# A change to a kernel

A Trainium2 kernel in raw Bass. Each change is traced through the code before it is run; then its result is given, and at the end why.

## The inputs

From the reference program:

~~~python
kernel_name = 'mk_decoder_preln_d4_seqx_r4_181b19'
~~~

The reference program's inputs, by name, type and shape:

~~~text
x: float32 [2, 512, 256]
ctx_1024: float32 [2, 1024, 256]
fside_BxSxS2_0: float32 [2, 512, 1024]
mask_BxS2_if1: int32 [2, 1024]
mask_BxSxS2_ik1: int32 [2, 512, 1024]
L0_attn_ln1_w: float32 [256]
L0_attn_ln1_b: float32 [256]
L0_attn_conv_w: float32 [256, 1, 4]
L0_attn_conv_b: float32 [256]
L0_attn_qk_w: float32 [256, 256]
L0_attn_v_w: float32 [256, 256]
L0_attn_g_w: float32 [256, 256]
L0_attn_g_b: float32 [256]
L0_attn_o_w: float32 [256, 256]
L0_attn_onorm_w: float32 [256]
L0_attn_onorm_b: float32 [256]
L0_attn_gamma_attn: float32 [16, 1, 1]
L0_attn_ln2_w: float32 [256]
L0_attn_ln2_b: float32 [256]
L0_attn_gate_w: float32 [1024, 256]
L0_attn_up_w: float32 [1024, 256]
L0_attn_down_w: float32 [256, 1024]
L0_attn_gamma1: float32 [256]
L0_attn_gamma2: float32 [256]
L0_ffn_A: float32 [6, 100, 16]
L0_ffn_B: float32 [6, 16, 256]
L0_ffn_w_gate: float32 [256, 6]
L0_ffn_wt_w: float32 [256, 256]
L0_ffn_wt_b: float32 [256]
L0_ffn_wd_w: float32 [256, 256]
L0_ffn_wd_b: float32 [256]
L0_ffn_scale: float32 [1]
L1_attn_time_mix_k: float32 [256]
L1_attn_time_mix_v: float32 [256]
L1_attn_time_mix_r: float32 [256]
L1_attn_W_k: float32 [256, 256]
L1_attn_W_v: float32 [256, 256]
L1_attn_W_r: float32 [256, 256]
L1_attn_W_o: float32 [256, 256]
L1_attn_time_decay: float32 [256]
L1_attn_time_first: float32 [256]
L1_xattn_W0: float32 [256, 256]
L1_xattn_W1: float32 [256, 256]
L1_ffn_w1: float32 [1024, 256]
L1_ffn_b1: float32 [1024]
L1_ffn_w2: float32 [256, 1024]
L1_ffn_b2: float32 [256]
L2_attn_w_qkv: float32 [3072, 256]
L2_attn_w_proj: float32 [256, 1024]
L2_attn_b_proj: float32 [256]
L2_xattn_wq_k: float32 [256, 256]
L2_xattn_wq_b: float32 [256]
L2_xattn_wk_k: float32 [256, 256]
L2_xattn_wk_b: float32 [256]
L2_xattn_wv_k: float32 [256, 256]
L2_xattn_wv_b: float32 [256]
L2_xattn_wo_k: float32 [256, 256]
L2_xattn_wo_b: float32 [256]
L2_ffn_Win: float32 [256, 64]
L2_ffn_bin_: float32 [64]
L2_ffn_W1: float32 [64, 16]
L2_ffn_b1: float32 [64, 16]
L2_ffn_W2: float32 [64, 16]
L2_ffn_b2: float32 [64]
L2_ffn_Wout: float32 [64, 256]
L2_ffn_bout: float32 [256]
L3_attn_W_attn: float32 [256, 768]
L3_attn_b_attn: float32 [768]
L3_attn_W_proj: float32 [256, 256]
L3_attn_b_proj: float32 [256]
L3_attn_temperature: float32 [1]
L3_xattn_Wq: float32 [1024, 256]
L3_xattn_bq: float32 [1024]
L3_xattn_Wk: float32 [1024, 256]
L3_xattn_bk: float32 [1024]
L3_xattn_Wv: float32 [1024, 256]
L3_xattn_bv: float32 [1024]
L3_xattn_Wo: float32 [256, 1024]
L3_xattn_bo: float32 [256]
L3_ffn_W1: float32 [1024, 256]
L3_ffn_b1: float32 [1024]
L3_ffn_W2: float32 [256, 1024]
L3_ffn_b2: float32 [256]
~~~

## The kernel

This version passes the check below. Parts that the changes do not touch are left out, as marked.

~~~python
from contextlib import ExitStack
import concourse.bass as bass
import concourse.mybir as mybir
import numpy as np
from concourse.alu_op_type import AluOpType as OP
ACT = mybir.ActivationFunctionType
AX = mybir.AxisListType
F32 = mybir.dt.float32
BF16 = mybir.dt.bfloat16
I32 = mybir.dt.int32
I16 = mybir.dt.int16
F32R = mybir.dt.float32r
B, S, D, S2 = 2, 512, 256, 1024
NT = B * S
P = 128
K = 1024
DC = D // P
FF = 1024
FC = FF // P
H = 16
E_, L_, R_ = 6, 100, 16
LN_EPS = 1e-5
BIG = 1e30
# ... lines 24 to 49 left out
MHA = {
# ... lines 51 to 57 left out
        self.sem, self.step, self.n = sem, step, 0
# ... lines 59 to 63 left out
    def up(self):
        self.line.n += self.line.step
        return self.line.sem, self.line.step
def view(t, off, *dims):
    n = int(np.prod(dims))
    ap = t[:, off:off + n]
    if len(dims) == 1:
        return ap
    names = "abcd"[:len(dims)]
    pat = "p (" + " ".join(names) + ") -> p " + " ".join(names)
    return ap.rearrange(pat, **{k: v for k, v in zip(names[1:], dims[1:])})
def half(n):
    return slice(n * S, (n + 1) * S)
class Kernel:
    LINES = dict(pe=24, dve=36, act=30, pool=16, dma=26)
    def __init__(self, nc, ctx, aps):
        self.nc, self.a = nc, aps
        self.pe, self.dve, self.act, self.pool, self.sp = nc.tensor, nc.vector, nc.scalar, nc.gpsimd, nc.sync
        self.lines = {e: [Line(ctx.enter_context(nc.semaphore(f"{e}_{i}")), 16 if e == "dma" else 1)
                          for i in range(n)] for e, n in self.LINES.items()}
        self.turn = dict.fromkeys(self.LINES, 0)
        self.stage_end = Signal(Line(ctx.enter_context(nc.semaphore("stage_end")), 1))
        self.stages = 0
        self.ahead = {}
        def sb(name, cols, dt=F32):
            return ctx.enter_context(nc.sbuf_tensor(name, [P, cols], dt))
        self.X = view(sb("resid", DC * NT), 0, DC, NT)
        self.Hn = view(sb("normed", DC * NT), 0, DC, NT)
        self.ctxK = view(sb("ctx_keys", 16 * D), 0, 16, D)
        self.ctxT = view(sb("ctx_feat", DC * B * S2), 0, DC, B * S2)
        self.WA = sb("arena_a", 8192)
        self.WB = sb("arena_b", 8192)
        self.wst = [sb("head_weights", 3 * DC * P + P + 8), sb("head_weights_2", 3 * DC * P + P + 8)]
        self.extra = sb("extra", 2048)
        self.vec = sb("vecs", NVEC)
        self.one = sb("mean_matrix", P)
        self.iden = sb("identity", P)
        self.small = sb("small", 256)
        norm = sb("norm_parts", 3 * S)
        self.sq, self.tmp = view(norm, 0, DC, S), view(norm, 2 * S, S)
        const = sb("constants", 3)
        self.eps, self.ln15, self.e9 = (const[:, j:j + 1] for j in range(3))
        self.ps = ctx.enter_context(nc.psum_tensor("ps", [P, 4096], F32))
    def signals(self, engine, n):
        lines = self.lines[engine]
        out = []
        for _ in range(n):
            out.append(Signal(lines[self.turn[engine] % len(lines)]))
            self.turn[engine] += 1
        return out
    def slot(self, i):
        return self.ps[:, i * 1024:(i + 1) * 1024]
    def bank(self, i):
        return self.ps[:, i * S:(i + 1) * S]
    def beat(self, bank, n):
        ib = self.iden[:, :].bitcast(BF16)
        for _ in range(n):
# ... lines 121 to 124 left out
        return Norm(self, self.halves(self.X), self.halves(self.Hn), [self.bank(i) for i in banks], [self.sq] * 2,
                    [self.tmp] * 2, spare=self.bank(spare))
    def col(self, name, c=0):
        return self.vec[:, VCOL[name] + c:VCOL[name] + c + 1]
# ... lines 129 to 138 left out
    def __init__(self, k, src, dst, bank, sq, tmp, w=None, b=None, put=None, spare=None):
        self.k, self.src, self.dst, self.bank, self.sq, self.tmp = k, src, dst, bank, sq, tmp
        self.w, self.b, self.put, self.spare = w, b, put, spare
        self.shared, self.early = sq[0] is sq[1], 0
# ... lines 143 to 145 left out
    def mean(self, pe, n, *ready, beats=0):
        self.k.beat(self.spare, beats)
        for w in ready:
            pe.wait_ge(*w)
        for c in range(DC):
            mm = pe.matmul(self.bank[n], self.k.one[:, :], self.src[n][:, c, :], start=c == 0, stop=c == 1)
        mm.then_inc(*self.mean_done.up())
    def centre(self, dve, n):
        dve.wait_ge(*self.mean_done(n + 1))
        for c in range(DC):
            op = dve.tensor_tensor(self.dst[n][:, c, :], self.src[n][:, c, :], self.bank[n], OP.subtract)
        op.then_inc(*self.centred.up())
    def square(self, act, n):
        act.wait_ge(*self.centred(n + 1))
        if n and self.shared:
            act.wait_ge(*self.var_done(n))
        act.activation(self.sq[n], self.dst[n], ACT.Square).then_inc(*self.squared.up())
    def var(self, pe, n, beats=0):
        self.k.beat(self.spare, beats)
        pe.wait_ge(*self.squared(n + 1))
        for c in range(DC):
            mm = pe.matmul(self.bank[n], self.k.one[:, :], self.sq[n][:, c, :], start=c == 0, stop=c == 1)
        mm.then_inc(*self.var_done.up())
    def root(self, act, n):
        act.wait_ge(*self.var_done(n + 1))
        if n and self.shared:
            act.wait_ge(*self.out(n))
        act.activation(self.tmp[n], self.bank[n], ACT.Ln, bias=self.k.eps).then_inc(*self.logged.up())
        act.wait_ge(*self.logged(n + 1))
        act.activation(self.tmp[n], self.tmp[n], ACT.Exp, scale=-0.5).then_inc(*self.rooted.up())
# ... lines 176 to 202 left out
    def open_tensor(self, pe):
        if self.early < 1:
            self.mean(pe, 0)
        self.mean(pe, 1)
        if self.early < 2:
            self.var(pe, 0, beats=5)
    def open_scalar(self, act):
        self.begin_scalar(act)
        self.square(act, 1)
    def open_vector(self, dve):
        if self.early < 1:
            self.centre(dve, 0)
        self.centre(dve, 1)
        if self.early < 2:
            self.scale(dve, 0)
def group(pe, ps, wT, src, kts, m, waits=()):
# ... lines 219 to 221 left out
        for kt in range(kts):
# ... lines 223 to 227 left out
    W = {n: view(A, i * 512, 2, 256) for i, n in enumerate(("qk", "v", "g", "o"))}
    Wg, Wu, Wd = view(A, 2048, 2, FF), view(A, 4096, 2, FF), view(A, 6144, FC, D)
    cosT, blk = view(Bt, 0, 2, S), view(Bt, 1024, P)
# ... lines 231 to 234 left out
    xc, kk, v, gate, cs, r3, sq = ([at(b, o * K, DC, S) for b in range(B)] for o in range(7))
    tmp = [at(b, 7 * K, S) for b in range(B)]
    dec, rdec = view(w, 15 * K, 2, S), view(w, 16 * K, 2, S)
    ones, gam = view(w, 17 * K, S), view(w, 17 * K + S, S)
    kr, out, ao, norm, h2 = kk, v, xc, r3, xc
    hid = [at(b, K, FC, S) for b in range(B)]
    sil = [[at(b, 6 * K + j * S, S) for j in range(2)] for b in range(B)]
    Hn = k.halves(k.Hn)
    ln1, nxt = k.ln, k.next
    if nxt:
        nxt.early = 2
    bank = lambda *i: [k.bank(j) for j in i]
# ... lines 247 to 252 left out
    k_out, k_sq, v_out, inverse, n_log, n_inv, g_out, o_out, silu = k.signals("act", 9)
    tap, decay, floored, khat, state, kr_done, decayed, memory, x2_done, hidden, resid = k.signals("dve", 11)
    padded, scalars, shifted, x_early = k.signals("pool", 4)
    GATE, UP = (2, 3), (4, 5)
    def sync(sp):
        sp.dma_start(A[:, 0:2048], a["w_l0_attn"][:, 0:2048]).then_inc(*weights_in.up())
        sp.dma_start(cosT, a["cos"].rearrange("(c p) t -> p c t", p=P)).then_inc(*cos_in.up())
        sp.dma_start(blk, a["blockdiag"]).then_inc(*cos_in.up())
        sp.dma_start(A[:, 2048:8192], a["w_l0_attn"][:, 2048:8192]).then_inc(*mlp_in.up())
        k.load_context(sp)
# ... lines 263 to 268 left out
        ln2.mean(pe, 0, ln1.out(1), beats=9)
        ln1.mean(pe, 1)
        ln2.var(pe, 0, beats=12)
        ln1.var(pe, 1)
        ln2.mean(pe, 1, ln1.out(2), beats=9)
# ... lines 274 to 316 left out
        ln4.mean(pe, 0, x2_done(1), beats=10)
        ln3.var(pe, 1)
        ln4.var(pe, 0)
        ln4.mean(pe, 1, x2_done(2), beats=8)
# ... lines 321 to 358 left out
        act.activation(rdec, rdec, ACT.Exp, scale=-1.0).then_inc(*inverse.up())
# ... lines 360 to 497 left out
    def close(dve, n):
        dve.wait_ge(*x_early(n + 1))
        for m in range(DC):
            dve.wait_ge(*downed(2 * n + m + 1))
            op = dve.scalar_tensor_tensor(out=k.X[:, m, half(n)], in0=k.bank(m), scalar=k.col("L0_attn_gamma2", m),
                                          in1=k.X[:, m, half(n)], op0=OP.mult, op1=OP.add)
        op.then_inc(*resid.up())
    def gpsimd(pool):
        pool.memset(hpad[:, :, :, 0:3], 0.0).then_inc(*padded.up())
        col = VCOL["L0_attn_gamma1"]
# ... lines 508 to 527 left out
    ln, nxt = k.ln, k.next
    if nxt:
        nxt.early = 2
    scored, mixed = k.signals("pe", 2)
    (gelu,) = k.signals("act", 1)
    (resid,) = k.signals("dve", 1)
    def sync(sp):
        l0_ffn_loads(k, sp)
        l1_attn_loads(k, sp)
# ... lines 537 to 598 left out
    (loaded,) = k.signals("dma", 1)
# ... lines 600 to 613 left out
    PT = view(w, 3 * K, E_, NT)
    prob = [view(w, 9 * K + 1024 * j, n) for j in range(2)]
# ... lines 616 to 620 left out
    ln, nxt = k.ln, k.next
    if nxt:
        nxt.early = 2
    l0_ffn_loads(k, k.sp)
    loaded = k.ahead["l0_ffn"]
    token, value, logit, turn, delta, down = k.signals("pe", 6)
    exped, turned, grown, logged = k.signals("act", 4)
    token_out, value_out, pick, weighed, z_done, bias_done, guard, resid = k.signals("dve", 8)
# ... lines 629 to 693 left out
    def close(pe, h):
        pe.wait_ge(*z_done(h + 1))
        for m in range(DC):
            for c in range(DC):
                mm = pe.matmul(k.slot(h)[:, half(m)], WD[:, c, m * P:(m + 1) * P], zb[:, c, half(h)], start=c == 0,
                               stop=c == DC - 1)
            mm.then_inc(*down.up())
# ... lines 701 to 798 left out
    def gpsimd(pool):
        for h in range(B):
            pool.wait_ge(*ln.out(h + 1))
            pool.tensor_tensor(k.X[:, :, half(h)], k.X[:, :, half(h)], k.Hn[:, :, half(h)], OP.add).then_inc(*x_early.up())
# ... lines 803 to 809 left out
    (loaded,) = k.signals("dma", 1)
# ... lines 811 to 814 left out
    W = {n: view(A, 6144 + i * 512, 2, 256) for i, n in enumerate(("k", "v", "r", "o"))}
# ... lines 816 to 818 left out
    kk, sp, sn, v, lr = at(3), at(4), at(5), at(6), at(7)
# ... lines 820 to 824 left out
    Hn = k.halves(k.Hn)
    ps = lambda i: k.ps[:, i * S:(i + 2) * S].rearrange("p (c s) -> p c s", c=DC)
    K_BANK, V_BANK, R_BANK = (0, 2), 6, 4
    ln, nxt = k.ln, k.next
    if nxt:
        nxt.early = 2
    l1_attn_loads(k, k.sp)
    loaded = k.ahead["l1_attn"]
    k_, v_, r_, o_ = k.signals("pe", 4)
    part, k_out, uk_out, v_out, r_exp, r_log, prev_exp, new_exp, old_exp, cur_exp, total_log, inverse = k.signals("act", 12)
    keep, mix, setup, peak, prev, top, old, total, fresh, state, blend, gate, y, resid = k.signals("dve", 14)
    new_diff, prev_low, cur_diff, cur_v = k.signals("dve", 4)
    def sync(sp_):
        l1_xattn_loads(k, sp_)
# ... lines 839 to 979 left out
        def close(b):
            dve.wait_ge(*o_(b + 1))
            dve.tensor_tensor(k.X[:, :, half(b)], ps(K_BANK[b]), k.X[:, :, half(b)], OP.add).then_inc(*resid.up())
# ... lines 983 to 1021 left out
        (self.done,) = k.signals("dve", 1)
    def largest(self, dve, src):
        dve.tensor_reduce(self.am, src, AX.X, OP.max, apply_absolute_value=True).then_inc(*self.done.up())
    def gpsimd(self, pool):
        pool.wait_ge(*self.done(1))
        pool.partition_all_reduce(self.al, self.am, P, bass.bass_isa.ReduceOp.max).then_inc(*self.over_all.up())
    def scale(self, dve):
        dve.wait_ge(*self.over_all(1))
        dve.tensor_scalar(self.s, self.al, 1e-6, 1.0 / 127, OP.max, OP.mult).then_inc(*self.done.up())
        dve.wait_ge(*self.done(2))
        dve.reciprocal(self.inv, self.s).then_inc(*self.done.up())
        dve.wait_ge(*self.done(3))
# ... lines 1034 to 1040 left out
    w_in, mask_in = k.ahead["l1_xattn"] = k.signals("dma", 2)
# ... lines 1042 to 1045 left out
    W = [view(Bt, 0, 2, D), view(Bt, 512, 2, D)]
# ... lines 1047 to 1049 left out
    prob = [view(w, (7 + j) * K, S2) for j in range(3)]
    PT = [view(w, (10 + j) * K, 8, P) for j in range(2)]
    out = [view(w, 12 * K + j * D, D) for j in range(2)]
    sm = view(k.small, 0, 64)
    s_psum = [k.slot(0), k.slot(1)]
    t_psum, o_psum, f_psum = [k.bank(4), k.bank(5)], k.bank(6)[:, 0:D], k.bank(7)[:, 0:D]
# ... lines 1056 to 1059 left out
    N = len(units)
    ln, nxt = k.ln, k.next
    if nxt:
        nxt.early = 1
    l1_xattn_loads(k, k.sp)
    w_in, mask_in = k.ahead["l1_xattn"]
    (ffn_in,) = k.signals("dma", 1)
    keyed, scored, turn, pv, finished = k.signals("pe", 5)
    key_out, exped, turned, put = k.signals("act", 4)
    masked, maxed, recip, added, resid = k.signals("dve", 5)
# ... lines 1070 to 1072 left out
    def sync(sp):
        sp.dma_start(A[:, 0:4096], a["w_l1_ffn"]).then_inc(*ffn_in.up())
# ... lines 1075 to 1077 left out
        for step in range(N + 3):
# ... lines 1079 to 1137 left out
        for step in range(N + 2):
# ... lines 1139 to 1174 left out
        for step in range(N + 3):
# ... lines 1176 to 1212 left out
    def close(dve, b):
        dve.wait_ge(*added(4 * (b + 2) + 4))
        dve.tensor_tensor(k.X[:, :, half(b)], k.X[:, :, half(b)], u[:, :, half(b)], OP.add).then_inc(*resid.up())
    def gpsimd(pool):
        for j in range(2):
            quant[j].gpsimd(pool)
# ... lines 1219 to 1249 left out
    def sync(sp):
        l2_attn_loads(k, sp)
# ... lines 1252 to 1355 left out
def l2_attn(k):
# ... lines 1357 to 1361 left out
    NE, NS = 3, 2
# ... lines 1363 to 1403 left out
    def sync(sp):
        for g in range(2, G):
            sp.wait_ge(*part(made(g - 2, "v")))
            sp.dma_start(weights[g % 2], a["w_L2_attn"][g][:, 0:768]).then_inc(*w_in[g % 2].up())
        sp.wait_ge(*scored(per * (G - 1)))
        sp.dma_start(wo, a["wo_L2_attn"]).then_inc(*wo_in.up())
        sp.wait_ge(*part(len(CHUNKS)))
        thin_loads(k, sp, "L2_xattn")
# ... lines 1412 to 1661 left out
def thin_heads(k, name):
# ... lines 1663 to 1673 left out
    G, NEG = view(k.WA, 0, B, 4, S2), view(k.WB, 0, B, 4, S2)
# ... lines 1675 to 1704 left out
    ORDER = [("q", 0)] + [("k", t0) for t0 in range(0, NK if grouped else S, S)] + [("q", S)] + \
# ... lines 1706 to 1724 left out
    def fetch(sp, head):
        z = head % 2
        for blk, n in ((0, 3), (3, 2), (5, 1)):
            sp.dma_start(qs[z][blk * dh:(blk + n) * dh, 0:NT],
                         scr_q[head, 0:n].rearrange("j f t -> (j f) t")).then_inc(*stack[z].up())
        sp.dma_start(ks[z][0:ROWS, 0:NK], scr_k[head].rearrange("j f t -> (j f) t")).then_inc(*stack[z].up())
        if not grouped:
            sp.dma_start(slope[z], a["slopes"][head:head + 1].partition_broadcast(P)).then_inc(*stack[z].up())
# ... lines 1733 to 1759 left out
    def tensor(pe):
# ... lines 1761 to 1789 left out
        for step in range(N + 9):
# ... lines 1791 to 1838 left out
            if grouped and 0 <= i < N and i % 4 == 3:
                h, b, _ = where(i)
# ... lines 1841 to 1862 left out
    def turn_back(pe, n):
        pe.wait_ge(*put(N // 4 - 1 + n))
        if n:
            pe.wait_ge(*fin(2))
        for m in range(DC):
            for qt in range(4):
                mm = pe.transpose(k.bank(m)[:, qt * P:(qt + 1) * P], O[:, 4 * n + qt, m * P:(m + 1) * P], k.iden[:, :])
            mm.then_inc(*finished.up())
    def close(pe, n):
        pe.wait_ge(*fin(2 * n + 2))
        for m in range(DC):
            for c in range(DC):
                mm = pe.matmul(k.bank(2 + 2 * n + m), W[3][:, c, m * P:(m + 1) * P], oT[:, c, half(n)], start=c == 0,
                               stop=c == DC - 1)
            mm.then_inc(*final.up())
    def scalar(act):
        ln.open_scalar(act)
        for x, (m, which, t0) in enumerate(CHUNKS):
            z = x % 3
            if which == "k":
# ... lines 1883 to 1885 left out
                act.activation(rest[2 * z], k.slot(x % 4)[:, 0:S], ACT.Identity,
                               bias=bqk[:, 2 + m:3 + m]).then_inc(*k_plain.up())
# ... lines 1888 to 1892 left out
        for step in range(N + 8):
# ... lines 1894 to 1902 left out
            if 0 <= i < N:
# ... lines 1904 to 1907 left out
                act.activation(p, p, ACT.Exp, scale=-1.0, bias=minmax[:, i % 8:i % 8 + 1],
                               accum_out=sums[:, i % 8:i % 8 + 1]).then_inc(*exped.up())
# ... lines 1910 to 1933 left out
    def gather(act, n):
        for m in range(DC):
            act.wait_ge(*finished(2 * n + m + 1))
            act.activation(oT[:, m, half(n)], k.bank(m), ACT.Copy).then_inc(*fin.up())
    def vector(dve):
# ... lines 1939 to 1977 left out
        for step in range(N + 10):
            i = step - 9
            if 0 <= i < N and i % 4 == 3:
                _, b, _ = where(i)
                head = i // 8
                dve.wait_ge(*folded(i // 4 + 1))
                dve.wait_ge(*inverse(i + 1))
                dve.tensor_tensor(O[:, b * 4:b * 4 + 4, head * dh:(head + 1) * dh],
                                  o_psum[1][:, 0:4 * dh].rearrange("p (q d) -> p q d", q=4),
                                  recip[:, i % 16 - 3:i % 16 + 1].unsqueeze(2).broadcast_to([P, 4, dh]),
                                  OP.mult).then_inc(*put.up())
            i = step - 3
            if 0 <= i < N:
                dve.wait_ge(*exped(i + 1))
                if i >= 16:
                    dve.wait_ge(*put(i // 4 - 3))
                dve.reciprocal(recip[:, i % 16:i % 16 + 1], sums[:, i % 8:i % 8 + 1]).then_inc(*inverse.up())
                if grouped:
                    _, b, qt = where(i)
                    n4 = keys * 5 // 8
                    dve.tensor_tensor(prob[i % NP][:, 0:n4], prob[i % NP][:, 0:n4], G[:, b, qt, 0:n4],
                                      OP.mult).then_inc(*weighed.up())
            i = step - 1
            if 0 <= i < N:
                h, b, qt = where(i)
                n = n_keys(i)
                dve.wait_ge(*scored(i + 1))
                if i >= NP:
                    dve.wait_ge(*turn(halves * (i - NP + 1)))
                if i >= 8:
                    dve.wait_ge(*exped(i - 7))
# ... lines 2009 to 2011 left out
                dve.tensor_tensor_reduce(prob[i % NP][:, 0:n], s_psum[i % NS][:, 0:n], add, -1.0, BIG * 3e8, OP.add,
                                         OP.min, minmax[:, i % 8:i % 8 + 1]).then_inc(*maxed.up())
            i = step - 4
            if 0 <= i < N and on_vector(i):
                nt = n_keys(i) // P
                dve.wait_ge(*turn(i + 1))
                if i >= 8:
                    dve.wait_ge(*pv(i // 4 - 1))
                dve.tensor_copy(PT[i // 4 % 2][:, 0:nt, i % 4 * P:(i % 4 + 1) * P],
                                t_psum[i % 2][:, 0:nt * P].rearrange("p (k t) -> p k t", t=P)).then_inc(*turned_dve.up())
# ... lines 2022 to 2026 left out
    def absorb(dve, n):
        for m in range(DC):
            dve.wait_ge(*final(2 * n + m + 1))
            op = dve.scalar_tensor_tensor(out=k.X[:, m, half(n)], in0=k.bank(2 + 2 * n + m),
                                          scalar=k.col(name + ("_wo_b" if grouped else "_b_proj"), m),
                                          in1=k.X[:, m, half(n)], op0=OP.add, op1=OP.add)
        op.then_inc(*resid.up())
    def gpsimd(pool):
        if not grouped:
            pool.memset(k.WB[:, 2 * K:6 * K], 0.0).then_inc(*cleared.up())
        for x, (m, which, t0) in enumerate(CHUNKS):
            pool.wait_ge(*rest1(x + 1))
            pool.tensor_scalar((QP if which == "q" else KP)[:, 1, m, t0:t0 + S], rest[2 * (x % 3) + 1], 1.0, 0.0,
                               OP.mult, OP.add).then_inc(*middle.up())
        if grouped:
            pool.wait_ge(*field(2))
            for i in range(N):
                _, b, qt = where(i)
                n4 = keys * 5 // 8
                pool.wait_ge(*exped(i + 1))
                pool.tensor_tensor(prob[i % NP][:, n4:], prob[i % NP][:, n4:], G[:, b, qt, n4:],
                                   OP.mult).then_inc(*weighed_pool.up())
        else:
            pool.wait_ge(*field(1))
            for head in range(H):
                z = head % 2
                pool.wait_ge(*stack[z](per_fetch * (head // 2 + 1)))
                if head >= 2:
                    pool.wait_ge(*maxed(8 * (head - 1)))
                pool.tensor_scalar(bias[z], rel, slope[z], 1.0, OP.mult, OP.mult).then_inc(*biased.up())
    sync(k.sp)
    tensor(k.pe)
    scalar(k.act)
# ... lines 2060 to 2066 stand in the diff
    if "l2_ffn" in k.ahead:
        return
    (loaded,) = k.signals("dma", 1)
    k.ahead["l2_ffn"] = loaded
    for o, n, name in ((0, 256, "win"), (256, 512, "w1"), (768, 512, "w2"), (1280, 256, "wout")):
        sp.dma_start(k.WB[:, o:o + n], k.a["l2f_" + name]).then_inc(*loaded.up())
def l2_ffn(k):
    w, Bt = k.work, k.WB
    M = 64
    win, w1, w2, wo = view(Bt, 0, 2, P), view(Bt, 256, FC // 2, P), view(Bt, 768, FC, M), view(Bt, 1280, D)
    s, g2 = ([view(w, o + n * S, S) for n in range(B)] for o in (0, K))
    hid = [view(w, (2 + 4 * n) * K, FC, S) for n in range(B)]
    gate_bank, ring, down_bank, out_bank = (0, 1), (2, 4), (6, 7), (0, 2)
    ln, nxt = k.ln, k.next
    if nxt:
        nxt.early = 1
    l2_ffn_loads(k, k.sp)
    loaded = k.ahead["l2_ffn"]
    gate, up, down, out = k.signals("pe", 4)
    gate_out, relu_act, down_out = k.signals("act", 3)
    relu_dve, resid = k.signals("dve", 2)
    def sync(sp):
        thin_loads(k, sp, "L3_attn")
# ... lines 2090 to 2118 left out
    def tensor(pe):
        ln.open_tensor(pe)
        pe.wait_ge(*loaded(4))
        enter(pe, 0)
        ln.var(pe, 1)
        rise(pe, 0)
        enter(pe, 1)
        fall(pe, 0)
        rise(pe, 1)
        leave(pe, 0)
        fall(pe, 1)
        if nxt:
            nxt.mean(pe, 0, resid(1))
        leave(pe, 1)
    def scalar(act):
        def enter(n):
            act.wait_ge(*gate(n + 1))
            act.activation(s[n], k.bank(gate_bank[n]), ACT.Identity, bias=k.col("L2_ffn_bin_")).then_inc(*gate_out.up())
        def rise(n):
            for j in range(FC // 2):
                i = n * FC // 2 + j
                act.wait_ge(*up(i + 1))
                act.activation(hid[n][:, 2 * j, :], k.bank(ring[i % 2]), ACT.Relu,
                               bias=k.col("L2_ffn_b1", 2 * j)).then_inc(*relu_act.up())
# ... lines 2143 to 2199 left out
    def gpsimd(self, pool):
        pool.wait_ge(*self.done(1))
        pool.partition_all_reduce(self.al, self.am, P, bass.bass_isa.ReduceOp.add).then_inc(*self.over_all.up())
# ... lines 2203 to 2208 left out
def l3_xattn(k):
    a, w = k.a, k.work
    nh, rows, nk, G = 2, 64, S // P, MHA["L3_xattn"]["groups"]
# ... lines 2212 to 2214 left out
    PT = [view(w, (6 + 4 * j) * K, nh, nk, S) for j in range(2)]
    weights = [x[:, 0:898] for x in k.wst]
    W = [[view(x, 256 * j, 2, P) for j in range(3)] for x in weights]
    causal, wo, oT = view(k.WB, 0, S), view(k.WB, S, G, D), view(k.WA, 0, G, NT)
    w_ffn = [k.WB[:, 2560 + 2048 * j:2560 + 2048 * (j + 1)] for j in range(2)]
    NP = 4
    spare = k.ctxK.rearrange("p k d -> p (k d)")
    prob = [spare[:, j * K:(j + 1) * K].rearrange("p (h s) -> p h s", h=nh) for j in range(NP)]
    minmax = [k.small[:, 2 * j:2 * j + 2] for j in range(4)]
    sums = [k.small[:, 8 + 2 * j:10 + 2 * j] for j in range(4)]
    recip = [k.small[:, 16 + 2 * j:18 + 2 * j] for j in range(4)]
# ... lines 2226 to 2231 left out
    CHUNKS = [(0, what, n, at) for what, n, at in (("q", 0, -6), ("k", 0, -5), ("q", 1, -4), ("k", 1, -3))]
# ... lines 2233 to 2237 left out
    chunk_at = {at: x for x, (_, _, _, at) in enumerate(CHUNKS)}
# ... lines 2239 to 2245 left out
    part, scored, turn, pv, final = k.signals("pe", 5)
    k_out, exped, turned_0, gathered = k.signals("act", 4)
    q_out, v_out, maxed, inverse, turned_1, resid = k.signals("dve", 6)
    (weighed,) = k.signals("pool", 1)
    chunk_out = lambda x: {"q": q_out, "k": k_out, "v": v_out}[CHUNKS[x][1]](2 * CHUNKS[x][0] + CHUNKS[x][2] + 1)
    def sync(sp):
        sp.dma_start(causal, a["causal"]).then_inc(*consts_in.up())
        sp.dma_start(wo, a["wo_L3_xattn"]).then_inc(*consts_in.up())
        sp.dma_start(k.WB[:, 2560:6656], a["w_l3_ffn"]).then_inc(*ffn_in.up())
        for g in range(2, G):
            sp.wait_ge(*v_out(2 * g - 2))
            sp.wait_ge(*k_out(2 * g - 2))
            sp.dma_start(weights[g % 2], a["w_L3_xattn"][g]).then_inc(*w_in[g % 2].up())
    def tensor(pe):
        ln.open_tensor(pe)
        for step in range(-6, N + 7):
            i = step
            if 0 <= i < N:
                g, b, qt = unit(i)
                n, q0 = n_keys(i), b * S + qt * P
# ... lines 2266 to 2380 left out
    def vector(dve):
        ln.open_vector(dve)
        for step in range(-6, N + 4):
# ... lines 2384 to 2427 left out
            if 0 <= i < N:
                qt, j, nt = i % nk, i // nk, i % nk + 1
# ... lines 2430 to 2462 left out
def l3_ffn(k):
    W1 = k.tern[:, 0:2048].rearrange("p (c f) -> p c f", c=2)
    W2 = k.tern[:, 2048:4096].rearrange("p (c f) -> p c f", c=FC)
    parts = k.scope.enter_context(k.nc.sbuf_tensor("parts", [P, 10 * S + 4 * NT], F32R))
# ... lines 2467 to 2470 left out
    Hn = k.halves(k.Hn)
# ... lines 2472 to 2476 left out
    x_low, high, low, resid = k.signals("dve", 4)
    def sync(sp):
        for n in range(B):
            sp.wait_ge(*resid(n + 1))
            sp.dma_start(k.a["out"].rearrange("(c p) t -> p c t", p=P)[:, :, half(n)],
                         k.X[:, :, half(n)]).then_inc(*stored.up())
        sp.wait_ge(*stored(B))
# ... lines 2484 to 2509 left out
    def scalar(act):
        def split(n):
            act.wait_ge(*ln.out(n + 1))
            act.activation(xhi[n], Hn[n], ACT.Copy).then_inc(*x_high.up())
# ... lines 2514 to 2525 left out
    def vector(dve):
        def split(n):
            dve.wait_ge(*x_high(n + 1))
            dve.tensor_tensor(xlo[n], Hn[n], xhi[n].bitcast(F32), OP.subtract).then_inc(*x_low.up())
        def close(n):
            dve.wait_ge(*down(n + 1))
            for d in range(DC):
                op = dve.scalar_tensor_tensor(out=k.X[:, d, half(n)], in0=k.bank(DOWN[n][d]),
                                              scalar=k.col("L3_ffn_b2", d), in1=k.X[:, d, half(n)], op0=OP.add, op1=OP.add)
            op.then_inc(*resid.up())
# ... lines 2536 to 2559 left out
def decoder(nc, a, stages):
    with ExitStack() as ctx:
# ... lines 2562 to 2570 left out
        k.dve.memset(k.one[:, :], 1.0 / D).then_inc(*consts.up())
# ... lines 2572 to 2578 left out
        for i, s in enumerate(order):
# ... lines 2580 to 2582 left out
            with ExitStack() as scope:
# ... lines 2584 to 2587 left out
                if cols:
                    k.work = scope.enter_context(nc.sbuf_tensor(f"work_{s}", [P, cols], F32))
# ... lines 2590 to 2592 left out
        if stage is not l3_ffn:
            (stored,) = k.signals("dma", 1)
            k.sp.dma_start(a["out"].rearrange("(c p) t -> p c t", p=P), k.X).then_inc(*stored.up())
            k.sp.wait_ge(*stored(1))
# ... lines 2597 to 2604 left out
def lay_out(i):
# ... lines 2606 to 2628 left out
    def packs(*ws):
        return np.concatenate([kxm(np.ascontiguousarray(w)).reshape(P, -1) for w in ws], axis=1)
    o["w_l0_attn"] = packs(*(i["L0_attn_" + n].T for n in ("qk_w", "v_w", "g_w", "o_w", "gate_w", "up_w", "down_w")))
    idx = np.linspace(0.0, 1.0, D // H, dtype=f)
    freqs = (f(10.0) ** idx)[None, :] * np.arange(H, dtype=f)[:, None]
    ang = np.arange(S, dtype=f)[:, None] * freqs.reshape(1, D)
    o["cos"] = np.ascontiguousarray(np.cos(ang.astype(np.float64)).astype(f).T)
    o["l0f_AT"] = np.ascontiguousarray(i["L0_ffn_A"].transpose(2, 0, 1).reshape(R_, E_ * L_))
    o["l0f_B"] = np.ascontiguousarray(i["L0_ffn_B"].transpose(1, 0, 2))
    o["l0f_gate"] = kxm(i["L0_ffn_w_gate"])
    o["l0f_wt"] = kxm(np.ascontiguousarray(i["L0_ffn_wt_w"].T))
    o["l0f_wd"] = kxm(np.ascontiguousarray(i["L0_ffn_wd_w"].T))
    o["l0f_wtb"] = i["L0_ffn_wt_b"]
    o["rank"] = np.tile(np.arange(E_, 0, -1, dtype=f), (P, 1))
    o["w_l1_attn"] = packs(*(i["L1_attn_W_" + n].T for n in "kvro"))
    o["w_l1_xattn"] = packs(i["L1_xattn_W0"].T, i["L1_xattn_W1"].T)
# ... lines 2645 to 2651 stand in the diff
    o["l2f_win"] = packs(np.concatenate([i["L2_ffn_Win"]] * 2, axis=1))
    w1, w2 = np.zeros((M, M, 16), f), np.zeros((M, 16, M), f)
    for m in range(M):
        w1[m, m], w2[m, :, m] = i["L2_ffn_W1"][m], i["L2_ffn_W2"][m]
    o["l2f_w1"] = np.ascontiguousarray(w1.reshape(M, FC // 2, 2, P).transpose(2, 0, 1, 3).reshape(P, FF // 2))
    o["l2f_w2"] = packs(w2.reshape(FF, M))
    o["l2f_wout"] = np.concatenate([i["L2_ffn_Wout"]] * 2)
    wqkv = i["L2_attn_w_qkv"].reshape(3, 1024, D)
    wa, ba = i["L3_attn_W_attn"].reshape(D, 3, D), i["L3_attn_b_attn"].reshape(3, D)
    heads = {
        "L2_attn": ([wqkv[j].T for j in range(3)], [z1024] * 3, i["L2_attn_w_proj"].T),
        "L2_xattn": ([i[f"L2_xattn_w{n}_k"] for n in "qkv"], [i[f"L2_xattn_w{n}_b"] for n in "qkv"], i["L2_xattn_wo_k"]),
        "L3_attn": ([wa[:, j] for j in range(3)], [ba[j] for j in range(3)], i["L3_attn_W_proj"]),
        "L3_xattn": ([i["L3_xattn_W" + n].T for n in "qkv"], [i["L3_xattn_b" + n] for n in "qkv"], i["L3_xattn_Wo"].T),
    }
    for n, (ws, bs, wo) in heads.items():
        if MHA[n]["dh"] == 16:
            o["w_" + n] = packs(*ws, wo)
            o["bqk_" + n] = np.concatenate([x.reshape(2, P).T for x in bs[:2]], axis=1)
            o["bv_" + n] = np.ascontiguousarray(bs[2])
            continue
        G, rows, dh = MHA[n]["groups"], MHA[n]["rows"], MHA[n]["dh"]
        wp = [kxm(head_pack(w, rows, dh)).reshape(P, DC, G, P) for w in ws]
        o["w_" + n] = np.zeros((G + 2, P, 3 * DC * P + P + 2), f)
        o["w_" + n][:G, :, :768] = np.stack(wp).transpose(3, 1, 0, 2, 4).reshape(G, P, 3 * DC * P)
        bp = [head_pack(b[None], rows, dh).reshape(G, P) for b in bs]
# ... lines 2678 to 2681 left out
    o["fold"] = np.tile(np.eye(32, 16, dtype=f), (4, 1))
# ... lines 2683 to 2698 left out
~~~

## The check

Each version is built for the chip and then run in the instruction-level simulator with its race detector on. The run must end, and the outputs must be finite and agree with the reference within bounds. A version can fail by a data race, a semaphore race, a deadlock, NaN or inf, wrong values, a read of memory that it has not written, or a refusal by the build. The simulator fills memory that was never written with NaN and refuses most reads of bytes that still belong to an earlier tile. The race detector takes semaphore waits and drains, with what follows from them, as order. Queue order serves between TensorE's matmuls and transposes, except in the row-tile case below; on another engine it does not order a compute instruction's write after an earlier compute instruction's read, whatever the distance. It also counts as data races, when nothing orders them, two engines on one PSUM bank and 32-partition quadrant, reads included; two matmuls from different row tiles of one tiling mode into one bank and quadrant; and two Pool instructions in which different Q7 cores both read or both write the same 16 partitions, the cores being counted from each operand's start partition. A wait on an engine's compute instruction covers its earlier compute instructions. Most reads of SBUF or PSUM bytes last written under another tensor's name are refused, padding included.

## Change 1, to the kernel above

~~~diff
--- before.py
+++ after.py
@@ -2060,7 +2060,395 @@
     vector(k.dve)
     gpsimd(k.pool)
 def l2_xattn(k):
-    thin_heads(k, "L2_xattn")
+    a, w, name, dh = k.a, k.work, "L2_xattn", 16
+    NK, nk, keys, ROWS = B * S2, S2 // P, S2, 96
+    scr_q = k.nc.dram_tensor("parts_q_" + name, (H, dh, 3, NT), BF16, kind="Internal").ap()
+    scr_k = k.nc.dram_tensor("parts_k_" + name, (H, dh, 3, NK), BF16, kind="Internal").ap()
+    W = [view(k.extra, 512 * j, 2, D) for j in range(4)]
+    bv, bqk, fold = k.wst[0][:, 0:D], k.wst[0][:, D:D + 4], view(k.small, 128, dh)
+    GT, NEG = view(k.WA, 0, B, nk, S), view(k.WB, 0, B, 4, S2)
+    norm = [k.sq.rearrange("p c s -> p (c s)"), k.tmp]
+    PT = [view(w, 4 * j * K, nk, S) for j in range(2)]
+    O, oT = view(w, 8 * K, 8, D), view(w, 16 * K, DC, NT)
+    partial = [view(w, 10 * K + j * S, S) for j in range(2)]
+    v = view(w, 11 * K, B * nk, D)
+    qs = [view(w, 15 * K + z * S, S).bitcast(BF16) for z in range(2)]
+    ks = [view(w, (16 + z) * K, K).bitcast(BF16) for z in range(2)]
+    vh = [view(t, o, B * nk, 32) for t, o in ((k.extra, 1024), (norm[1], 0))]
+    spare = k.ctxK.rearrange("p k d -> p (k d)")
+    NP, NS = 4, 2
+    prob = [spare[:, j * keys:(j + 1) * keys] for j in range(NP)]
+    s_psum = [k.ps[:, z * keys:(z + 1) * keys] for z in range(NS)]
+    t_psum, o_psum, f_psum = [k.bank(4), k.bank(5)], k.bank(6), k.bank(7)
+    minmax, sums, recip = (k.small[:, o:o + n] for o, n in ((0, 8), (8, 8), (16, 16)))
+    N = H * B * 4
+    where = lambda i: (i // 8 % 2, i % 8 // 4, i % 4)
+    FIRST = [("k", 0, 0), ("k", 0, S), ("q", 0, 0), ("k", 0, 2 * S), ("k", 0, 3 * S), ("q", 0, S)]
+    LATER = [("k", 1, t * S) for t in range(4)] + [("q", 1, t * S) for t in range(2)]
+    CHUNKS = FIRST + LATER
+    NF = len(FIRST)
+    chunk_at = {10 + 4 * j: NF + j for j in range(len(LATER))}
+    JOBS = FIRST[:5] + [("v", 0, j) for j in range(4)] + FIRST[5:] + [("v", 1, j) for j in range(4)]
+    RING = (0, 1, 2, 4, 6)
+    count = lambda x, which: sum(ch[0] == which for ch in CHUNKS[:x])
+    rest = [[view(w, (j % 3) * K + h * S, S) if j < NF else norm[0][:, h * S:(h + 1) * S] for h in range(2)]
+            for j in range(len(CHUNKS))]
+    parts = [(view(w, 3 * K + 768 * j, 768) if j < NF else k.wst[1][:, 0:768]).bitcast(BF16).rearrange(
+        "p (j t) -> p j t", j=3) for j in range(len(CHUNKS))]
+    ln, nxt = k.ln, k.next
+    if nxt:
+        nxt.early = 1
+    thin_loads(k, k.sp, name)
+    loaded = k.ahead[name]
+    mask_in, group_in, stored, even_in, odd_in = k.signals("dma", 5)
+    part, valued, scored, turn, pv, folded, finished, final = k.signals("pe", 8)
+    k_plain, hi, picked, exped, gathered, turned, fin = k.signals("act", 7)
+    q_plain, rest1, low, values, zeroed, maxed, inverse, weighed, put, resid = k.signals("dve", 10)
+    neg, middle, weighed_pool = k.signals("pool", 3)
+    stack = [even_in, odd_in]
+    stacked = lambda head: 6 * (head // 2 + 1) + (6 if head % 2 == 0 else 0)
+    plain = lambda x: (q_plain if CHUNKS[x][0] == "q" else k_plain)(count(x + 1, CHUNKS[x][0]))
+    def freed(y):
+        what, b, j = JOBS[y]
+        return values(4 * b + j + 1) if what == "v" else plain(CHUNKS.index(JOBS[y]))
+    def fetch(sp, head, q, t):
+        z = head % 2
+        for blk, n in ((0, 3), (3, 2), (5, 1)):
+            sp.dma_start(qs[z][blk * dh:(blk + n) * dh, q].rearrange("(j f) t -> j f t", f=dh),
+                         scr_q[head][:, 0:n, q].rearrange("f j t -> j f t")).then_inc(*stack[z].up())
+        for j, (blk, n) in enumerate(((0, 3), (3, 2), (5, 1))):
+            sp.dma_start(ks[z][blk * dh:(blk + n) * dh, t].rearrange("(j f) t -> j f t", f=dh),
+                         scr_k[head][:, j, t].unsqueeze(0).broadcast_to([n, dh, t.stop - t.start])).then_inc(*stack[z].up())
+    def store(sp, x):
+        which, m, t0 = CHUNKS[x]
+        sp.wait_ge(*low(x + 1))
+        sp.dma_start((scr_q if which == "q" else scr_k)[8 * m:8 * m + 8, :, :, t0:t0 + S].rearrange(
+            "h f j t -> (h f) j t"), parts[x]).then_inc(*stored.up())
+    def sync(sp):
+        mask, group = a["mask2"].rearrange("b (q p) k -> b p q k", p=P), a["groupT"].rearrange("b (t p) q -> b p t q", p=P)
+        for b in range(B):
+            sp.dma_start(NEG[:, b].bitcast(I32), mask[b]).then_inc(*mask_in.up())
+        for x in range(NF):
+            if x == 3:
+                sp.wait_ge(*stored(3))
+                fetch(sp, 0, slice(0, S), slice(0, S2))
+                for b in range(B):
+                    sp.dma_start(GT[:, b], group[b]).then_inc(*group_in.up())
+            store(sp, x)
+        sp.wait_ge(*stored(NF))
+        fetch(sp, 0, slice(S, NT), slice(S2, NK))
+        fetch(sp, 1, slice(0, NT), slice(0, NK))
+        for head in range(2, H):
+            for step, x in chunk_at.items():
+                if 8 * (head - 2) < step + 4 <= 8 * (head - 1):
+                    store(sp, x)
+            if head == 8:
+                sp.wait_ge(*stored(len(CHUNKS)))
+            sp.wait_ge(*scored(8 * (head - 1)))
+            fetch(sp, head, slice(0, NT), slice(0, NK))
+        sp.wait_ge(*maxed(N))
+        l2_ffn_loads(k, sp)
+    def chunk(pe, x, ps):
+        which, m, t0 = CHUNKS[x]
+        rows = k.Hn if which == "q" else k.ctxT
+        for c in range(DC):
+            mm = pe.matmul(ps, W[which == "k"][:, c, m * P:(m + 1) * P], rows[:, c, t0:t0 + S], start=c == 0,
+                           stop=c == DC - 1)
+        mm.then_inc(*part.up())
+    def tensor(pe):
+        ln.open_tensor(pe)
+        pe.wait_ge(*loaded(4))
+        for y, (what, b, j) in enumerate(JOBS):
+            ps = k.bank(RING[y % 5])
+            if what == "q":
+                pe.wait_ge(*ln.out(j // S + 1))
+            if y >= 5:
+                pe.wait_ge(*freed(y - 5))
+            if what == "v":
+                for kt in range(2):
+                    for c in range(DC):
+                        t0 = b * S2 + (2 * j + kt) * P
+                        mm = pe.matmul(ps[:, kt * D:(kt + 1) * D], k.ctxT[:, c, t0:t0 + P], W[2][:, c, :], start=c == 0,
+                                       stop=c == DC - 1)
+                mm.then_inc(*valued.up())
+            else:
+                chunk(pe, CHUNKS.index(JOBS[y]), ps)
+            if y == 3:
+                ln.var(pe, 1)
+        pe.wait_ge(*values(8))
+        pe.wait_ge(*plain(NF - 1))
+        for step in range(N + 11):
+            i = step
+            if i < N:
+                h, b, qt = where(i)
+                q0 = b * S + qt * P
+                if i == 0:
+                    pe.wait_ge(*even_in(6))
+                elif i % 8 == 0 or i == 4:
+                    pe.wait_ge(*stack[h](stacked(i // 8)))
+                if i >= NS:
+                    pe.wait_ge(*maxed(i - NS + 1))
+                for o in range(0, keys, S):
+                    mm = pe.matmul(s_psum[i % NS][:, o:o + S], qs[h][0:ROWS, q0:q0 + P],
+                                   ks[h][0:ROWS, b * keys + o:b * keys + o + S], start=True, stop=True)
+                mm.then_inc(*scored.up())
+            i = step - 4
+            if 0 <= i < N:
+                pe.wait_ge(*exped(i + 1))
+                for z in range(2):
+                    if i:
+                        pe.wait_ge(*(turned if z else weighed)(i))
+                    for kt in range(4):
+                        o = (4 * z + kt) * P
+                        mm = pe.transpose(t_psum[z][:, kt * P:(kt + 1) * P], prob[i % NP][:, o:o + P], k.iden[:, :])
+                    mm.then_inc(*turn.up())
+            i = step - 6
+            if 0 <= i < N and i % 4 == 3:
+                h, b, _ = where(i)
+                if i % 8 == 3:
+                    pe.wait_ge(*picked(i // 8 + 1))
+                pe.wait_ge(*weighed(i + 1))
+                if i >= 4:
+                    pe.wait_ge(*gathered(i // 4))
+                for kt in range(4):
+                    pe.matmul(o_psum[32 * kt:32 * kt + 32, :], vh[h][:, b * nk + kt, :], PT[i // 4 % 2][:, kt, :],
+                              start=True, stop=False)
+                pe.wait_ge(*weighed_pool(i + 1))
+                for kt in range(4):
+                    mm = pe.matmul(o_psum[32 * kt:32 * kt + 32, :], vh[h][:, b * nk + 4 + kt, :],
+                                   PT[i // 4 % 2][:, 4 + kt, :], start=False, stop=True)
+                mm.then_inc(*pv.up())
+            i = step - 9
+            if 0 <= i < N and i % 4 == 3:
+                u = i // 4
+                pe.wait_ge(*gathered(u + 1))
+                if u:
+                    pe.wait_ge(*put(u))
+                if step - 2 in chunk_at:
+                    pe.wait_ge(*plain(chunk_at[step - 2]))
+                for qt in range(4):
+                    mm = pe.matmul(f_psum[:, qt * dh:(qt + 1) * dh], partial[u % 2][:, qt * P:(qt + 1) * P], fold,
+                                   start=True, stop=True)
+                mm.then_inc(*folded.up())
+            if step in chunk_at:
+                if step > 12:
+                    pe.wait_ge(*put((step - 10) // 4))
+                chunk(pe, chunk_at[step], f_psum)
+            if step == N + 6:
+                turn_back(pe, 0)
+            if step == N + 7:
+                close(pe, 0)
+        turn_back(pe, 1)
+        if nxt:
+            nxt.mean(pe, 0, resid(1))
+        close(pe, 1)
+    def turn_back(pe, n):
+        pe.wait_ge(*put(N // 4 - 1 + n))
+        if n:
+            pe.wait_ge(*fin(2))
+        for m in range(DC):
+            for qt in range(4):
+                mm = pe.transpose(k.bank(m)[:, qt * P:(qt + 1) * P], O[:, 4 * n + qt, m * P:(m + 1) * P], k.iden[:, :])
+            mm.then_inc(*finished.up())
+    def close(pe, n):
+        pe.wait_ge(*fin(2 * n + 2))
+        for m in range(DC):
+            for c in range(DC):
+                mm = pe.matmul(k.bank(2 + 2 * n + m), W[3][:, c, m * P:(m + 1) * P], oT[:, c, half(n)], start=c == 0,
+                               stop=c == DC - 1)
+            mm.then_inc(*final.up())
+    def scalar(act):
+        def split(x, ps):
+            which, m, _ = CHUNKS[x]
+            if which == "k":
+                act.wait_ge(*part(x + 1))
+                if x >= 3:
+                    act.wait_ge(*low(x - 2 if x < NF else x))
+                act.activation(rest[x][0], ps, ACT.Identity, bias=bqk[:, 2 + m:3 + m]).then_inc(*k_plain.up())
+            act.wait_ge(*plain(x))
+            if x > NF:
+                act.wait_ge(*stored(x))
+            act.activation(parts[x][:, 0, :], rest[x][0], ACT.Copy).then_inc(*hi.up())
+        ln.open_scalar(act)
+        for y, job in enumerate(JOBS):
+            if job[0] != "v":
+                split(CHUNKS.index(job), k.bank(RING[y % 5]))
+            if y == 3:
+                ln.root(act, 1)
+        act.wait_ge(*zeroed(2))
+        act.wait_ge(*stored(NF))
+        for step in range(N + 9):
+            j = step // 8 if step % 8 == 7 else -1
+            if step == 0 or (step % 8 == 7 and j < H - 1):
+                j += 1
+                if j:
+                    if j >= 2:
+                        act.wait_ge(*pv(2 * (j - 1)))
+                else:
+                    act.wait_ge(*values(8))
+                act.activation(vh[j % 2][:, :, 0:dh], v[:, :, j * dh:(j + 1) * dh], ACT.Copy).then_inc(*picked.up())
+            if step - 1 in chunk_at and CHUNKS[chunk_at[step - 1]][0] == "k":
+                split(chunk_at[step - 1], f_psum)
+            i = step - 2
+            if 0 <= i < N:
+                p = prob[i % NP]
+                act.wait_ge(*maxed(i + 1))
+                if i >= 8:
+                    act.wait_ge(*inverse(i // 4 - 1))
+                act.activation(p, p, ACT.Exp, scale=-1.0, bias=minmax[:, i % 8:i % 8 + 1],
+                               accum_out=sums[:, i % 8:i % 8 + 1]).then_inc(*exped.up())
+            if step - 2 in chunk_at and CHUNKS[chunk_at[step - 2]][0] == "q":
+                split(chunk_at[step - 2], f_psum)
+            i = step - 8
+            if 0 <= i < N and i % 4 == 3:
+                u = i // 4
+                act.wait_ge(*pv(u + 1))
+                if u >= 2:
+                    act.wait_ge(*folded(u - 1))
+                act.activation(partial[u % 2], o_psum, ACT.Copy).then_inc(*gathered.up())
+            i = step - 4
+            if 0 <= i < N:
+                act.wait_ge(*turn(2 * i + 2))
+                if i >= 8:
+                    act.wait_ge(*pv(i // 4 - 1))
+                act.activation(PT[i // 4 % 2][:, 4:8, i % 4 * P:(i % 4 + 1) * P],
+                               t_psum[1].rearrange("p (k t) -> p k t", t=P), ACT.Copy).then_inc(*turned.up())
+            if step == N + 7:
+                gather(act, 0)
+        gather(act, 1)
+        if nxt:
+            nxt.square(act, 0)
+    def gather(act, n):
+        for m in range(DC):
+            act.wait_ge(*finished(2 * n + m + 1))
+            act.activation(oT[:, m, half(n)], k.bank(m), ACT.Copy).then_inc(*fin.up())
+    def vector(dve):
+        def split_q(x, ps):
+            _, m, _ = CHUNKS[x]
+            dve.wait_ge(*part(x + 1))
+            if x >= 3:
+                dve.wait_ge(*low(x - 2 if x < NF else x))
+            dve.tensor_scalar(rest[x][0], ps, bqk[:, m:m + 1], 0.25, OP.add, OP.mult).then_inc(*q_plain.up())
+        def split_rest(x):
+            dve.wait_ge(*hi(x + 1))
+            dve.tensor_tensor(rest[x][1], rest[x][0], parts[x][:, 0, :], OP.subtract).then_inc(*rest1.up())
+        def split_low(x):
+            dve.wait_ge(*middle(x + 1))
+            dve.tensor_tensor(parts[x][:, 2, :], rest[x][1], parts[x][:, 1, :], OP.subtract).then_inc(*low.up())
+        ln.open_vector(dve)
+        dve.wait_ge(*loaded(4))
+        late = None
+        for y, (what, b, j) in enumerate(JOBS):
+            ps = k.bank(RING[y % 5])
+            if what == "v":
+                if late is not None:
+                    split_low(late)
+                    late = None
+                n = 4 * b + j
+                dve.wait_ge(*valued(n + 1))
+                dve.tensor_tensor(v[:, 2 * n:2 * n + 2, :], ps.rearrange("p (k d) -> p k d", k=2),
+                                  bv.unsqueeze(1).broadcast_to([P, 2, D]), OP.add).then_inc(*values.up())
+            else:
+                x = CHUNKS.index(JOBS[y])
+                if what == "q":
+                    split_q(x, ps)
+                split_rest(x)
+                if late is not None:
+                    split_low(late)
+                late = x
+                if x == 2:
+                    split_low(x)
+                    late = None
+            if y == 4:
+                ln.scale(dve, 1)
+        dve.wait_ge(*values(8))
+        dve.wait_ge(*ln.out(2))
+        for buf in vh:
+            dve.memset(buf, 0.0).then_inc(*zeroed.up())
+        dve.wait_ge(*stored(NF))
+        for step in range(N + 12):
+            i = step - 10
+            if 0 <= i < N and i % 4 == 3:
+                _, b, _ = where(i)
+                head = i // 8
+                dve.wait_ge(*folded(i // 4 + 1))
+                dve.wait_ge(*inverse(i // 4 + 1))
+                dve.tensor_tensor(O[:, b * 4:b * 4 + 4, head * dh:(head + 1) * dh],
+                                  f_psum[:, 0:4 * dh].rearrange("p (q d) -> p q d", q=4),
+                                  recip[:, i % 16 - 3:i % 16 + 1].unsqueeze(2).broadcast_to([P, 4, dh]),
+                                  OP.mult).then_inc(*put.up())
+            i = step - 3
+            if 0 <= i < N and i % 4 == 3:
+                dve.wait_ge(*exped(i + 1))
+                if i >= 16:
+                    dve.wait_ge(*put(i // 4 - 3))
+                dve.reciprocal(recip[:, i % 16 - 3:i % 16 + 1], sums[:, i % 8 - 3:i % 8 + 1]).then_inc(*inverse.up())
+            if step - 1 in chunk_at and CHUNKS[chunk_at[step - 1]][0] == "q":
+                split_q(chunk_at[step - 1], f_psum)
+            i = step - 1
+            if 0 <= i < N:
+                h, b, qt = where(i)
+                dve.wait_ge(*scored(i + 1))
+                if i >= NP:
+                    dve.wait_ge(*turn(2 * (i - NP + 1)))
+                if i >= 8:
+                    dve.wait_ge(*exped(i - 7))
+                if i % 4 == 0 and i < 8:
+                    dve.wait_ge(*neg(b + 1))
+                dve.tensor_tensor_reduce(prob[i % NP], s_psum[i % NS], NEG[:, b, qt, :], -1.0, BIG * 3e8, OP.add,
+                                         OP.min, minmax[:, i % 8:i % 8 + 1]).then_inc(*maxed.up())
+            i = step - 4
+            if 0 <= i < N:
+                h, b, qt = where(i)
+                if i == 0 or i == 4:
+                    dve.wait_ge(*group_in(b + 1))
+                dve.wait_ge(*turn(2 * i + 1))
+                if i >= 8:
+                    dve.wait_ge(*pv(i // 4 - 1))
+                dve.tensor_tensor(PT[i // 4 % 2][:, 0:4, qt * P:(qt + 1) * P], t_psum[0].rearrange("p (k t) -> p k t", t=P),
+                                  GT[:, b, 0:4, qt * P:(qt + 1) * P], OP.mult).then_inc(*weighed.up())
+            if step - 2 in chunk_at:
+                split_rest(chunk_at[step - 2])
+            if step - 3 in chunk_at:
+                split_low(chunk_at[step - 3])
+            if step == N + 8:
+                absorb(dve, 0)
+        if nxt:
+            nxt.centre(dve, 0)
+        absorb(dve, 1)
+    def absorb(dve, n):
+        for m in range(DC):
+            dve.wait_ge(*final(2 * n + m + 1))
+            op = dve.scalar_tensor_tensor(out=k.X[:, m, half(n)], in0=k.bank(2 + 2 * n + m), scalar=k.col(name + "_wo_b", m),
+                                          in1=k.X[:, m, half(n)], op0=OP.add, op1=OP.add)
+        op.then_inc(*resid.up())
+    def gpsimd(pool):
+        def split_middle(x):
+            pool.wait_ge(*rest1(x + 1))
+            pool.tensor_scalar(parts[x][:, 1, :], rest[x][1], 1.0, 0.0, OP.mult, OP.add).then_inc(*middle.up())
+        for x in range(NF):
+            split_middle(x)
+            if x in (2, 4):
+                b = x // 2 - 1
+                flat = NEG[:, b].rearrange("p q k -> p (q k)")
+                pool.wait_ge(*mask_in(b + 1))
+                pool.tensor_scalar(flat, flat.bitcast(I32), 1e9, -1e9, OP.mult, OP.add).then_inc(*neg.up())
+        for step in range(N + 5):
+            i = step - 5
+            if 0 <= i < N:
+                _, b, qt = where(i)
+                if i == 0 or i == 4:
+                    pool.wait_ge(*group_in(b + 1))
+                pool.wait_ge(*turned(i + 1))
+                p = PT[i // 4 % 2][:, 4:8, qt * P:(qt + 1) * P]
+                pool.tensor_tensor(p, p, GT[:, b, 4:8, qt * P:(qt + 1) * P], OP.mult).then_inc(*weighed_pool.up())
+            if step - 2 in chunk_at:
+                split_middle(chunk_at[step - 2])
+    sync(k.sp)
+    tensor(k.pe)
+    scalar(k.act)
+    vector(k.dve)
+    gpsimd(k.pool)
 def l3_attn(k):
     thin_heads(k, "L3_attn")
 def l2_ffn_loads(k, sp):
@@ -2645,7 +3033,7 @@
     o["mask1"] = np.ascontiguousarray(i["mask_BxS2_if1"])
     o["w_l1_ffn"] = packs(i["L1_ffn_w1"].T, i["L1_ffn_w2"].T)
     o["w_l3_ffn"] = packs(i["L3_ffn_W1"].T, i["L3_ffn_W2"].T)
-    o["group"] = np.ascontiguousarray(i["fside_BxSxS2_0"])
+    o["groupT"] = np.ascontiguousarray(i["fside_BxSxS2_0"].transpose(0, 2, 1))
     o["mask2"] = np.ascontiguousarray(i["mask_BxSxS2_ik1"])
     z1024 = np.zeros(1024, f)
     M = 64
~~~

### Trace

1. The hunks, in order.
   - Hunk 1 replaces `thin_heads(k, "L2_xattn")` with its own body. It uses scratch DRAM `scr_q`/`scr_k` in layout (H, dh, 3, T), `k.extra`, `wst`, WA (`GT`), WB (`NEG`), work columns up to 18K, and `ctxK` for `prob`. PSUM: `s_psum` banks 0-3, `t_psum` 4-5, `o_psum` 6, `f_psum` 7, set-up ring 0,1,2,4,6. DMA signals: `mask_in, group_in, stored, even_in, odd_in`. There are 8 PE, 7 ACT, 10 DVE and 3 Pool signals.
   - Hunk 2 replaces the input `group` with `groupT`, axes (b, key, query).

2. Shapes of the scores. `qs` holds blocks [q0,q1,q2,q0,q1,q0]. `ks` writes part j to n blocks with n = 3,2,1, giving [k0,k0,k0,k1,k1,k2]. The sum is q0k0+q1k0+q2k0+q0k1+q1k1+q0k2, over 96 rows = `ROWS`. The scale 0.25 sits in `split_q`. The arithmetic holds.

3. Group weights. `GT[:, b]` is p, t, q; `GT` has 2·8·512 = 8192 columns, exactly WA. `PT` has keys on partitions and queries on columns, so the product index agrees with `groupT`. The sums are taken by the Exp before the weighting, as in the replaced code.

4. Output path. Four matmuls with M = 32 write quadrants 0..3 of bank 6, each with K = 128, so they are one row tile and different column tiles. `start=True` clears bits only in its own quadrant, and the second four accumulate. `fold` is `eye(32,16)` stacked four times, so `partial.T @ fold` sums the quadrants. Columns 16..31 of `vh` are zeroed first (`zeroed(2)`), so no NaN enters.

5. Work layout. `PT` 0..8K, `O` 8K..10K, `partial` 10K..11K, `v` 11K..15K, `qs` 15K..16K, `ks` 16K..18K, `oT` 16K..18K. Does `oT` overwrite `ks` under a reader? `gather` waits `finished`, which PE raises after every score matmul; closed. `PT` overlays `rest` (0..3K) and `parts` (3K..7.5K), and both DVE and ACT pass `stored(NF)` first. The size of `k.work` is set in lines left out.

6. Reused small buffers. `vh[0]` is `extra` 1024..1535, which is W[2]; the memset follows `values(8)`. `vh[1]` is `k.tmp`; it follows `ln.out(2)`. Late `rest` is `k.sq`, last read by `ln.var(1)`, whose completion `root` on ACT needs. Late `parts` live in `wst[1]`, and ACT waits `stored(x)` for x > 6 before rewriting them.

7. Steady loop on the engines. i=4: DVE waits `turn(2)`, the transposes of prob 0. i=8: `exped(1)` guards minmax slot 0, ACT waits `inverse(1)`, and `PT[0]` writes wait `pv(1)`. i=19: the reciprocal waits `put(1)`. Bank 4 is rewritten after `weighed(i)`, bank 5 after `turned(i)`. Bank 7: chunk 6 at step 10 precedes the fold of step 12, which waits `plain(6)`, the count before chunk 6. Is that enough to protect chunk 6's data?

8. That reading needs care. `step - 2 in chunk_at` at step 12 gives x = 6, and `plain(6)` is evaluated through `CHUNKS[6]` = k, count(7,"k") = 5. That is the increment after chunk 6 has been read, so the suspicion falls. The chunk at 14 waits `put(1)`, also sound.

9. DMA patterns. `qs[z][...].rearrange("(j f) t -> j f t", f=dh)` has a second dimension stepping whole partitions. The Trainium skill's DMA page says such an SBUF-side pattern mis-addresses on the chip when not merged. Here j steps 16 rows and f one row, so the two can merge into one 48-partition dimension. Whether the builder merges them is not printed, so this stays a risk and not a finding.

10. Semaphore `even_in`. At x == 3, `fetch(sp, 0, slice(0, S), slice(0, S2))` issues 6 DMAs on it (total 6·16 = 96). After `stored(NF)`, `fetch(sp, 0, slice(S, NT), slice(S2, NK))` issues 6 more (total 192). PE at i=0 waits `even_in(6)` = 96, and at i=4 waits `stacked(0)` = 12, so 192.
    Does anything hold the second six back until the first six have landed? SP waits `low(4..6)` through `store`, then `stored(6)`. None of these depends on `even_in`. `stored` counts other DMAs, and the skill's DMA page says a later DMA's completion says nothing of an earlier one's remaining engines. PE itself waits `values(8)` and `plain(5)`, neither of which follows `even_in`. So twelve DMAs can be in flight when PE waits for 96, and early engine completions of the second six can supply part of the 96. The same page describes this case: two DMAs sharing one semaphore let a lower threshold pass early.

11. `mask_in`. SP issues both `dma_start(NEG[:, b]...)` back to back with 16 each. Pool waits `mask_in(b + 1)`, which at x = 2 is 16, then at x = 4 is 32. Nothing separates the DMAs, so 16 can be made of increments from both. Pool then reads and rewrites `NEG[:, 0]` while its load may still be landing. Pool's earlier wait `rest1(3)` comes from DVE and carries nothing about these loads.

12. `group_in` has the same form: both `GT[:, b]` loads are issued together. DVE and Pool wait `group_in(1)` = 16 at i=0 and 32 at i=4. Does another wait cover it? `stored(NF)` does not for Pool, which never waits for it. The gap is open.

13. For contrast, other DMA signals are closed. `stored(3)` is awaited by SP with only three issued. `odd_in` 6 per head, and head 3's fetch follows `scored(16)`, which needed `odd_in(6)`. Head 2's fetch follows `scored(8)`, after `even_in(12)`. The printed passing code likewise keeps `w_in[g % 2]` per slot and `weights_in`, `cos_in`, `mlp_in` apart.

14. Tail. `nxt.centre` writes Hn after both q chunks have been read. `l2_ffn_loads` writes WB after `maxed(N)`, the last NEG read. `close(0)` uses banks 2-3 after all scores were consumed, and `close(1)` banks 4-5 after the last weighting. Nothing opens here.

15. Weighing. The arithmetic, buffers and engine waits hold. Three intermediate thresholds, `mask_in(1)`, `group_in(1)` and `even_in(6)`, can be met by increments of different DMAs in flight. `mask_in(1)` is met first, in the set-up phase. The unordered data accesses follow from the same gap, but the ambiguous wait is the cause, so a semaphore race is the forecast. The doubt is whether the detector treats DMAs of one issuing queue as completing in order, and behind it the merged partition pattern of step 9.

Verdict before the run: it fails with a semaphore race (chance of passing: 37 in 100).

### Result

The version was refused by the build.

~~~text
AssertionError: Cannot rearrange SBTensorHandle or PSumTensorHandle across different partitions
  line 2979, in decoder: stage(k)
  line 2447, in l2_xattn: sync(k.sp)
  line 2134, in sync: fetch(sp, 0, slice(0, S), slice(0, S2))
  line 2117, in fetch: sp.dma_start(qs[z][blk * dh:(blk + n) * dh, q].rearrange("(j f) t -> j f t", f=dh),
~~~

## Trying a fix

Step 9's risk is the refusal: line 2117 in `fetch` splits SBUF partitions with `"(j f) t -> j f t"`, and the `ks` copy does likewise. One copy per 16-partition block avoids it, twelve per fetch. The partial waits of steps 10 to 12 are also made to cover every outstanding load.

~~~diff
--- before.py
+++ after.py
@@ -2107,5 +2107,5 @@
     neg, middle, weighed_pool = k.signals("pool", 3)
     stack = [even_in, odd_in]
-    stacked = lambda head: 6 * (head // 2 + 1) + (6 if head % 2 == 0 else 0)
+    stacked = lambda head: 12 * (head // 2 + 1) + (12 if head % 2 == 0 else 0)
     plain = lambda x: (q_plain if CHUNKS[x][0] == "q" else k_plain)(count(x + 1, CHUNKS[x][0]))
     def freed(y):
@@ -2114,10 +2114,7 @@
     def fetch(sp, head, q, t):
         z = head % 2
-        for blk, n in ((0, 3), (3, 2), (5, 1)):
-            sp.dma_start(qs[z][blk * dh:(blk + n) * dh, q].rearrange("(j f) t -> j f t", f=dh),
-                         scr_q[head][:, 0:n, q].rearrange("f j t -> j f t")).then_inc(*stack[z].up())
-        for j, (blk, n) in enumerate(((0, 3), (3, 2), (5, 1))):
-            sp.dma_start(ks[z][blk * dh:(blk + n) * dh, t].rearrange("(j f) t -> j f t", f=dh),
-                         scr_k[head][:, j, t].unsqueeze(0).broadcast_to([n, dh, t.stop - t.start])).then_inc(*stack[z].up())
+        for blk, (qj, kj) in enumerate(((0, 0), (1, 0), (2, 0), (0, 1), (1, 1), (0, 2))):
+            sp.dma_start(qs[z][blk * dh:(blk + 1) * dh, q], scr_q[head][:, qj, q]).then_inc(*stack[z].up())
+            sp.dma_start(ks[z][blk * dh:(blk + 1) * dh, t], scr_k[head][:, kj, t]).then_inc(*stack[z].up())
     def store(sp, x):
         which, m, t0 = CHUNKS[x]
@@ -2184,5 +2181,5 @@
                 q0 = b * S + qt * P
                 if i == 0:
-                    pe.wait_ge(*even_in(6))
+                    pe.wait_ge(*even_in(24))
                 elif i % 8 == 0 or i == 4:
                     pe.wait_ge(*stack[h](stacked(i // 8)))
@@ -2402,5 +2399,5 @@
                 h, b, qt = where(i)
                 if i == 0 or i == 4:
-                    dve.wait_ge(*group_in(b + 1))
+                    dve.wait_ge(*group_in(2))
                 dve.wait_ge(*turn(2 * i + 1))
                 if i >= 8:
@@ -2432,5 +2429,5 @@
                 b = x // 2 - 1
                 flat = NEG[:, b].rearrange("p q k -> p (q k)")
-                pool.wait_ge(*mask_in(b + 1))
+                pool.wait_ge(*mask_in(2))
                 pool.tensor_scalar(flat, flat.bitcast(I32), 1e9, -1e9, OP.mult, OP.add).then_inc(*neg.up())
         for step in range(N + 5):
@@ -2439,5 +2436,5 @@
                 _, b, qt = where(i)
                 if i == 0 or i == 4:
-                    pool.wait_ge(*group_in(b + 1))
+                    pool.wait_ge(*group_in(2))
                 pool.wait_ge(*turned(i + 1))
                 p = PT[i // 4 % 2][:, 4:8, qt * P:(qt + 1) * P]
~~~

Each copy now has two matching dimensions, partitions and time, and the six block pairs keep the 96-row product. Head 0 raises 24 completions, each later head 12, and `stacked` agrees. Waiting for both mask loads, both group loads and all 24 copies adds no cycle, since SP issues them without needing the waiting work. The risk is a fault further on that the refusal hid, such as left-out loads, the work size or another shape, so passing is somewhat likelier than not. Chance of passing: 62 in 100.

The patched version passed the check.

The run confirms that, with the copies in `fetch` rewritten, nothing else barred the build; the patched version was not run on a chip. The patch cures the refusal, and its waits order more than separate signals would: `even_in(24)` holds the first score for head 0's second twelve copies, and `mask_in(2)` and `group_in(2)` await both loads. Separate signals would keep that overlap. The wait changes were not run alone. Their ground is the rule that the increment of a DMA in flight which a wait does not count races with it when it is ordered neither after the wait nor after the increments that the wait counted; at Pool's waits the later loads of steps 11 and 12 are ordered after neither.

## Why change 1 failed

The deciding rule comes from the message: an SBUF or PSUM handle may not be rearranged across different partitions. The replaced body kept the SBUF side as a plain partition slice and rearranged the DRAM source instead. The Trainium skill's DMA page says that an SBUF-side pattern whose later dimension steps whole partitions builds and runs but mis-addresses; here the builder refuses the split before any pattern is lowered.

On a chip. The build refuses this version, so no program exists and nothing reaches a chip.

The trace in hindsight. Step 9 named the right expression, then wrote that the two dimensions "can merge" and left the matter as "a risk and not a finding". It assumed that the split could be formed at all.

The replaced `fetch` pointed the other way: there `qs[z][blk * dh:(blk + n) * dh, 0:NT]` stays plain and only the DRAM source is rearranged, as `"j f t -> (j f) t"`. The other printed SBUF rearranges keep `p` whole. The DMA page also advises blocking on the DRAM side.

Steps 10 to 12 found intermediate thresholds on semaphores shared by DMAs in flight. The DMA page supports that hazard, but the build stopped first, so it was not run in the failing version. The patched version does not have it: each of these waits asks for every load then outstanding on its signal.

Step 15 ranked this gap first, although a build refusal precedes any run.

To carry over. When a change rewrites a DMA to or from SBUF, check every `.rearrange` on the SBUF side: in this case a pattern that split the partition axis was refused, while plain partition slices with the blocks picked on the DRAM side were accepted.
